# A change to a kernel

A Trainium2 kernel in raw Bass. Each change is traced through the code before it is run; then its result is given, and at the end why.

## The inputs

The reference program's inputs, by name, type and shape:

~~~text
x: float32 [8, 256, 512]
ctx_2048: float32 [8, 256, 512]
mask_BxS2_bk0: bool [8, 256]
L0_xattn_q_w: float32 [512, 512]
L0_xattn_q_b: float32 [512]
L0_xattn_k_w: float32 [512, 512]
L0_xattn_k_b: float32 [512]
L0_xattn_v_w: float32 [512, 512]
L0_xattn_v_b: float32 [512]
L0_xattn_k_img_w: float32 [512, 512]
L0_xattn_k_img_b: float32 [512]
L0_xattn_v_img_w: float32 [512, 512]
L0_xattn_v_img_b: float32 [512]
L0_xattn_o_w: float32 [512, 512]
L0_xattn_o_b: float32 [512]
L0_xattn_norm_q_w: float32 [512]
L0_xattn_norm_k_w: float32 [512]
L0_xattn_norm_k_img_w: float32 [512]
L0_ffn_gate_weight: float32 [64, 512]
L0_ffn_w_gate: float32 [64, 512, 192]
L0_ffn_w_up: float32 [64, 512, 192]
L0_ffn_w_down: float32 [64, 192, 512]
L1_ffn_gate_w: float32 [1408, 512]
L1_ffn_up_w: float32 [1408, 512]
L1_ffn_down_w: float32 [512, 1408]
L1_ffn_gate_s: float32 [1408]
L1_ffn_up_s: float32 [1408]
L1_ffn_down_s: float32 [512]
~~~

## The kernel

This version passes the check below. Parts that the changes do not touch are left out, as marked.

~~~python
from contextlib import ExitStack
import numpy as np
import concourse.bass as bass
from concourse import mybir
F32 = mybir.dt.float32
F32R = mybir.dt.float32r
F16 = mybir.dt.float16
I32 = mybir.dt.int32
U32 = mybir.dt.uint32
U8 = mybir.dt.uint8
ALU = mybir.AluOpType
ACT = mybir.ActivationFunctionType
AX = mybir.AxisListType
P = 128
B, S, D = 8, 256, 512
T = B * S
NT = T // P
TPB = S // P
DC = D // P
NH, HD = 16, 32
HG = P // HD
E, K, I = 64, 8, 192
NBLK = T * K // P + E
GB = 4
# ... lines 25 to 28 left out
F, FC = 1408, 1408 // P
# ... lines 30 to 32 left out
class Steps:
    def __init__(self, nc, ctx, name, names, lag=4):
        self.sem, self.names, self.lag, self.at = ctx.enter_context(nc.semaphore(name)), names, lag, 0
# ... lines 36 to 39 left out
        self.at = (self.at + 1) % len(self.names)
        ins.then_inc(self.sem, 1)
    def value(self, unit, name):
# ... lines 43 to 48 stand in the diff
    def __init__(self, nc, ctx, name, eng=None):
        self.sem, self.n, self.eng = ctx.enter_context(nc.semaphore(name)), 0, eng
    def __call__(self, ins):
# ... lines 52 to 58 stand in the diff
    with ExitStack() as ctx:
        sb = lambda name, shape, dt=F32: ctx.enter_context(nc.sbuf_tensor(name, shape, dt))
        ps = lambda name, shape, dt=F32: ctx.enter_context(nc.psum_tensor(name, shape, dt))
        sem = lambda name: ctx.enter_context(nc.semaphore(name))
        with ExitStack() as arriving:
# ... lines 64 to 71 stand in the diff
        kms, qms, krs, qrs = sb("kms", [P, 2]), sb("qms", [P, 2]), sb("krs", [P, 1]), sb("qrs", [P, 1])
        eps, minus_half, mean_w = sb("rms_eps", [P, 1]), sb("p_minus_half", [P, 1]), sb("mean_w", [P, P])
        pk, pv, pkT, pqT = [ps(n, [P, D]) for n in ("pk", "pv", "pkT", "pqT")]
# ... lines 75 to 77 left out
        s_rows, s_o, s_id, s_mean_w, s_eps, s_apart = sem("p_rows"), sem("p_o"), sem("p_id"), sem("p_mean_w"), sem("p_eps"), sem("p_apart")
        s_high, s_low, s_mean, s_centred, s_qw = sem("p_w_high"), sem("p_w_low"), sem("p_mean"), sem("p_centred"), sem("p_qw")
        peK, peV, peQ = [Steps(nc, ctx, "p_pe" + n, [n]) for n in "kvq"]
        peKT, peQT = [Steps(nc, ctx, "p_pe" + n, [n]) for n in ("kT", "qT")]
        dveC, dveX, dveV = Steps(nc, ctx, "p_dveC", ["low"]), Steps(nc, ctx, "p_dveX", ["low"]), Steps(nc, ctx, "p_dveV", ["vb"])
        dveK, dveQ = Steps(nc, ctx, "p_dveK", ["kb", "kr"]), Steps(nc, ctx, "p_dveQ", ["qb", "qr", "qn"])
        dveS = Steps(nc, ctx, "p_dveS", ["stats", "mv"])
        actC, actX = Steps(nc, ctx, "p_actC", ["high"]), Steps(nc, ctx, "p_actX", ["high"])
        actK, actQ = Steps(nc, ctx, "p_actK", ["sq", "sd", "kn"]), Steps(nc, ctx, "p_actQ", ["sq", "sd"])
        actKT, actQT = Steps(nc, ctx, "p_actKT", ["kT"]), Steps(nc, ctx, "p_actQT", ["qT"])
        poolR = Steps(nc, ctx, "p_poolR", ["var", "rstd"])
        block = ctx.enter_context(nc.Block())
# ... lines 90 to 93 left out
        def _(eng):
            def weights(w):
                for n in range(2):
                    half = slice(n * DC // 2, (n + 1) * DC // 2)
                    eng.dma_start(raw_w[:, w, half, :], wT_in[w][:, half, :]).then_inc(s_w[w][n], 16)
            def context(t):
                peV.wait(eng, t - CBUF, "v")
                eng.dma_start(raw_c[:, t % CBUF, :, :], ctxT_in[t, :, :, :]).then_inc(s_c[t % CBUF], 16)
            def tokens(n):
# ... lines 103 to 109 left out
                eng.dma_start(x_at(n, raw_x, raw_c), xT_in[t, :, :, :]).then_inc(s_xT[t // (NT - 1)], 16)
            def residual(n):
                eng.dma_start(X[:, 4 * n:4 * n + 4, :],
                              x_in.rearrange("(n t p) d -> n p t d", p=P, t=4)[n]).then_inc(s_x[n], 16)
# ... lines 114 to 117 left out
            eng.dma_start(three, rows_in[0:3, :].unsqueeze(0).to_broadcast([P, 3, D])).then_inc(s_rows, 16)
            context(1)
            eng.dma_start(two[:, :, :], rows_in[3:5, :].unsqueeze(0).to_broadcast([P, 2, D])).then_inc(s_rows, 16)
            tokens(0)
            residual(0)
            eng.dma_start(o_row, rows_in[5:6, :].to_broadcast([P, D])).then_inc(s_o, 16)
# ... lines 124 to 131 left out
        @block.gpsimd
        def _(eng):
# ... lines 134 to 136 left out
            eng.memset(mean_w[:, :], 1.0 / D).then_inc(s_mean_w, 1)
            eng.memset(ident[:, :], 0.0).then_inc(s_id, 1)
# ... lines 139 to 144 stand in the diff
                dveS.wait(eng, t, "mv")
                poolR.done(eng.tensor_scalar_add(rstd[:, t:t + 1], mv[:, t % 2, 1:2], LN_EPS), "var")
                poolR.wait(eng, t, "var")
                poolR.done(eng.tensor_tensor(rstd[:, t:t + 1], rstd[:, t:t + 1], minus_half[:, :], ALU.pow), "rstd")
                eng.tensor_tensor(X[:, t, :], X[:, t, :], o_row, ALU.add)
        @block.tensor
        def _(eng):
            for x in (peK, peV, peQ, peKT, peQT):
                x.start(eng)
            def products(psum, high, low, w, first, ready):
                for c in range(DC):
                    if first:
# ... lines 157 to 163 left out
            def k(t):
                actC.wait(eng, t, "high")
                actK.wait(eng, t - 1, "kn")
# ... lines 167 to 170 left out
            def q(t):
                actX.wait(eng, t, "high")
                dveQ.wait(eng, t - 2, "qn")
                peQ.done(products(pq[t % 2], x_at(t, xh, ch), x_at(t, xl, cl), 0, t == 0, lambda: dveX.wait(eng, t, "low")), "q")
            def turn_k(t):
# ... lines 176 to 188 stand in the diff
                for c in range(DC):
# ... lines 190 to 196 stand in the diff
                if s == 0:
                    mean()
# ... lines 199 to 214 left out
        def _(eng):
# ... lines 216 to 240 left out
            def k_normed(t):
                deviation(actK, t, dveK, "kb", pk[:, :], kms)
                dveK.wait(eng, t, "kr")
                peKT.wait(eng, t - 1, "kT")
# ... lines 245 to 248 left out
                turned(actQT, t, peQT, "qT", qT, pqT, tile[t])
# ... lines 250 to 279 left out
        def _(eng):
# ... lines 281 to 310 left out
            def q_normed(t):
# ... lines 312 to 314 left out
                peQT.wait(eng, t - 1, "qT")
                dveQ.done(eng.scalar_tensor_tensor(qn, pq[t % 2][:, :], qrs[:, 0:1], w_row, ALU.mult, ALU.mult), "qn")
# ... lines 317 to 328 left out
            for s in range(NT - 1):
# ... lines 330 to 337 left out
                if s == 0:
                    eng.scalar_tensor_tensor(w_row, qn, -HD ** -0.5, w_row, ALU.mult, ALU.mult).then_inc(s_qw, 1)
# ... lines 340 to 359 left out
            q_normed(NT - 2)
            q_scaled(NT - 1)
# ... lines 362 to 368 stand in the diff
    ACT_HEAD = 2
    slots = range(SLOTS + 5)
    with ExitStack() as ctx:
# ... lines 372 to 378 stand in the diff
        pO = [ps(f"pO{j}", [P, S]) for j in range(2)]
        peS, peO = Steps(nc, ctx, "a_peS", ["S"]), Steps(nc, ctx, "a_peO", ["O"])
# ... lines 381 to 383 left out
        actE, actO = Steps(nc, ctx, "a_actE", ["E"]), Steps(nc, ctx, "a_actO", ["O"])
        poolN = Steps(nc, ctx, "a_poolN", ["N0", "N1"])
        zero, s_zero, s_rest = sb("zero", [P, D]), ctx.enter_context(nc.semaphore("a_zero")), ctx.enter_context(nc.semaphore("a_rest"))
        s_words = ctx.enter_context(nc.semaphore("a_words"))
        HIGHS, LOWS = range(8, 8 + DC), range(12, 12 + DC)
        s_wo, s_high = ctx.enter_context(nc.semaphore("a_wo")), ctx.enter_context(nc.semaphore("a_wo_high"))
        block = ctx.enter_context(nc.Block())
        @block.sync
        def _(eng):
            eng.dma_start(Wraw[:, :, :], a["attn_wT"][3]).then_inc(s_wo, 16)
# ... lines 394 to 400 left out
            eng.dma_start(ffn_gu[:, 0:half], a["ffn_gT"].rearrange("p c f -> p (c f)")).then_inc(s_words, 16)
            eng.dma_start(ffn_gu[:, half:2 * half], a["ffn_uT"].rearrange("p c f -> p (c f)")).then_inc(s_words, 16)
            eng.dma_start(ffn_d, a["ffn_dT"].rearrange("p f d -> p (f d)")).then_inc(s_words, 16)
# ... lines 404 to 411 left out
        def _(eng):
            for x in (peS, peT, peO):
                x.start(eng)
            def scores(s):
                u, x, b, g = place_of(s)
                actE.wait(eng, s - 2, "E")
                for h in range(TPB):
                    for i in range(PAIR):
                        rows = bass.ts(x * PAIR + i, HD)
                        m = eng.matmul(pS[s % 2][:, i, h, :], qT[rows, g, b * S + h * P:b * S + (h + 1) * P], kT[rows, g, bass.ts(b, S)],
                                       start=True, stop=True)
                peS.done(m, "S")
            def turn(s):
                u, x, b, g = place_of(s)
                for i in range(PAIR):
                    poolN.wait(eng, s, f"N{i}")
# ... lines 428 to 434 stand in the diff
                actO.wait(eng, u - 2, "O")
                for j in GH:
                    turned(eng, u, j)
                for kt in range(TPB):
                    for j in GH:
                        m = eng.matmul(pO[u % 2][bass.ts(j, HD), :], V[:, b * TPB + kt, g * P + j * HD:g * P + (j + 1) * HD],
                                       probT[:, u % 2, j, kt, :], start=kt == 0, stop=kt == TPB - 1)
# ... lines 442 to 450 left out
        def _(eng):
            for x in (dveM, dveR, dveT):
                x.start(eng)
            for s in slots:
                if s < SLOTS:
                    peS.wait(eng, s, "S")
                    actE.wait(eng, s - BUFS, "E")
                    dveM.done(eng.tensor_reduce(low[:, s % BUFS, :, :], pS[s % 2][:, :, :, :], axis=AX.X, op=ALU.min), "M")
                r = s - 1
                if 0 <= r < SLOTS:
                    actE.wait(eng, r, "E")
                    poolN.wait(eng, r - BUFS, "N1")
# ... lines 463 to 473 left out
        def _(eng):
            for x in (actE, actT, actO):
                x.start(eng)
            for s in slots:
                c = s - TURN
                if 0 <= c < SLOTS and c % PAIRS == ACT_HEAD // PAIR:
                    u, x, b, g = place_of(c)
                    peT.wait(eng, c, f"T{ACT_HEAD % PAIR}")
                    peO.wait(eng, u - 2, "O")
                    actT.done(eng.activation(probT[:, u % 2, ACT_HEAD, :, :], pT[ACT_HEAD % PAIR][:, :, :], ACT.Copy), f"T{ACT_HEAD}")
                if s < SLOTS:
                    dveM.wait(eng, s, "M")
                    peT.wait(eng, s - BUFS, f"T{PAIR - 1}")
                    dveR.wait(eng, s - BUFS, "R")
# ... lines 488 to 492 left out
                if s in HIGHS:
                    eng.wait_ge(s_wo, 16)
                    eng.activation(Wo[0][:, s - HIGHS[0], :], Wraw[:, s - HIGHS[0], :], ACT.Copy).then_inc(s_high, 1)
# ... lines 496 to 500 left out
        def _(eng):
            poolN.start(eng)
            eng.memset(zero[:, :], 0.0).then_inc(s_zero, 1)
            for s in range(SLOTS):
                dveR.wait(eng, s, "R")
                for i in range(PAIR):
                    w = prob[:, s % BUFS, i, :, :]
                    poolN.done(eng.tensor_tensor(w, w, inv[:, s % BUFS, i, :].unsqueeze(2).to_broadcast([P, TPB, S]), ALU.mult), f"N{i}")
                if s in LOWS:
                    c = s - LOWS[0]
                    eng.wait_ge(s_high, c + 1)
                    eng.tensor_tensor(Wo[1][:, c, :], Wraw[:, c, :], Wo[0][:, c, :].bitcast(F32), ALU.subtract)
def by_unit(eng, one, n, unroll, peel):
    assert (n - peel) % unroll == 0 and peel % unroll == 0
    with eng.Fori(0, (n - peel) // unroll) as i:
        for u in range(unroll):
# ... lines 517 to 523 stand in the diff
        sb = lambda name, shape, dt=F32: ctx.enter_context(nc.sbuf_tensor(name, shape, dt))
        ps = lambda name, shape, dt=F32: ctx.enter_context(nc.psum_tensor(name, shape, dt))
# ... lines 526 to 532 stand in the diff
        s_r, s_h, s_half, s_apart = sem("r_r"), [sem(f"r_h{i}") for i in range(HBUF)], sem("r_half"), sem("r_apart")
        peO, peH, peL = Steps(nc, ctx, "r_peO", ["o"]), Steps(nc, ctx, "r_peH", ["hT"]), Steps(nc, ctx, "r_peL", ["l"])
        dveO, dveX = Steps(nc, ctx, "r_dveO", ["oTl"]), Steps(nc, ctx, "r_dveX", ["x", "stats", "mv"])
        dveS = Steps(nc, ctx, "r_dveS", ["shift"])
        dveB = Steps(nc, ctx, "r_dveB", ["l", "top", "rest", "mask", "cum"])
        actO, actH, actT = Steps(nc, ctx, "r_actO", ["oTh"]), Steps(nc, ctx, "r_actH", ["h"]), Steps(nc, ctx, "r_actT", ["hT"])
        pool = Steps(nc, ctx, "r_pool", ["var", "rstd"])
        block = ctx.enter_context(nc.Block())
        @block.sync
        def _(eng):
            eng.dma_start(Wr[:, :, :], a["router_wT"]).then_inc(s_r, 16)
            for t in tiles:
                actH.wait(eng, t, "h")
                eng.dma_start(h_dram[bass.ts(t, P), :], h[:, t % HBUF, :]).then_inc(s_h[t % HBUF], 16)
            for s in s_h:
                eng.wait_ge(s, 16 * NT // HBUF)
# ... lines 549 to 559 left out
        @block.tensor
        def _(eng):
            for x in (peO, peH, peL):
                x.start(eng)
            def project_out(t):
                dveO.wait(eng, t, "oTl")
                dveX.wait(eng, t - 2, "x")
                for c in range(DC):
                    for n, (l, r) in enumerate(THREE):
                        m = eng.matmul(po[t % 2][:, :], oT[l][:, t % 2, c, :], Wo[r][:, c, :],
                                       start=c == 0 and n == 0, stop=c == DC - 1 and n == 2)
                peO.done(m, "o")
            def turn(t):
# ... lines 573 to 579 stand in the diff
                dveB.wait(eng, t - 2, "l")
                for c in range(DC):
                    m = eng.matmul(pl[t % 2][:, :], hT[:, t % 2, c, :], Wr[:, c, :], start=c == 0, stop=c == DC - 1)
# ... lines 583 to 592 left out
        @block.scalar
        def _(eng):
# ... lines 595 to 599 left out
            def norm(t):
                dveS.wait(eng, t, "shift")
                peH.wait(eng, t - HBUF, "hT")
                if t >= HBUF:
                    eng.wait_ge(s_h[t % HBUF], t // HBUF * 16)
                actH.done(eng.activation(h[:, t % HBUF, :], X[:, t, :], ACT.Identity, bias=lnp[:, t % 2, 1:2], scale=lnp[:, t % 2, 0:1]), "h")
            def turned(t):
                peH.wait(eng, t, "hT")
# ... lines 608 to 674 left out
def place(nc, a, W, Wgu, ffn_gu, s_ffn, L, mask16, cum16, m8, slot8, w8, blk_tok, endb, blk_tab, tab_dram):
    ROUND = 1.5 * 2.0 ** 23
    with ExitStack() as ctx:
        sb = lambda name, shape, dt=F32: ctx.enter_context(nc.sbuf_tensor(name, shape, dt))
        ps = lambda name, shape, dt=F32: ctx.enter_context(nc.psum_tensor(name, shape, dt))
        sem = lambda name: ctx.enter_context(nc.semaphore(name))
        before, ones16 = sb("before", [P, P], F16), sb("ones16", [P, P], F16)
# ... lines 682 to 692 left out
        both, part = key, key[:, :, :].bitcast(I32)
# ... lines 694 to 702 left out
        block = ctx.enter_context(nc.Block())
        @block.gpsimd
        def _(eng):
# ... lines 706 to 723 left out
            eng.tensor_tensor(marked[:, :, :], mask16[:, :, :], order[:, :].unsqueeze(1).to_broadcast([P, NT, E]), ALU.mult).then_inc(s_mark, 1)
        @block.tensor
        def _(eng):
            peL.start(eng)
            eng.wait_ge(s_signs, 1)
            eng.matmul(pcnt[:, :], ones16[:, :], cum16[:, NT - 1, :], start=True, stop=True).then_inc(s_count, 1)
# ... lines 730 to 759 left out
        def _(eng):
            for n in range(NWB):
                W.load(eng, n, n, W.s_landing[n])
            eng.dma_start(Wgu[:, :, :, :].rearrange("p n c f -> p (n c f)").bitcast(F32), ffn_gu).then_inc(s_ffn, 16)
# ... lines 764 to 769 left out
            eng.dma_start(blk_tab[0:1, :], tab_dram.rearrange("(o b) v -> o (b v)", o=1)).then_inc(s_tab2, 16)
            eng.wait_ge(s_tab2, 48)
        @block.vector
        def _(eng):
# ... lines 774 to 776 left out
            eng.tensor_tensor(L[:, :, :], L[:, :, :], m8[:, :, 0:1].to_broadcast([P, NT, E]), ALU.subtract).then_inc(s_sub, 1)
# ... lines 778 to 861 left out
class ExpertWeights:
    def __init__(self, nc, ctx, both, a):
        sb = lambda name, shape, dt=F32: ctx.enter_context(nc.sbuf_tensor(name, shape, dt))
        sem = lambda name: both.enter_context(nc.semaphore(name))
# ... lines 866 to 872 left out
    def load(self, eng, n, buf, landing):
        eng.dma_start(self.raw_gu[:, bass.ds(buf * DC, DC), :], self.a["exp_gu"][n]).then_inc(landing, 16)
        eng.dma_start(self.raw_d[:, bass.ds(buf * 2, 2), :], self.a["exp_d"][n]).then_inc(landing, 16)
# ... lines 876 to 903 left out
def each_group(eng, begin, groups, one):
# ... lines 905 to 908 left out
    with eng.Fori(0, (NBLK // GB - least) // four) as n:
        first = eng.snap(n * four + least, min_val=least, max_val=NBLK // GB - four)
        with eng.If(first < groups):
            with eng.Fori(0, four) as j:
                i = eng.snap(first + j, min_val=least, max_val=NBLK // GB - 1)
                with eng.If(i < groups):
                    one(i)
def norm_scales(nc, ctx, name, eng, link, mv, lnp, s_var, s_root):
    link(eng.tensor_scalar_add(mv[:, :, 1], mv[:, :, 1], LN_EPS))
    eng.sem_inc(s_var, 1)
    eng.wait_ge(s_root, 1)
    link(eng.reciprocal(lnp[:, :, 0], lnp[:, :, 0]))
    link(eng.scalar_tensor_tensor(lnp[:, :, 1], mv[:, :, 0], -1.0, lnp[:, :, 0], ALU.mult, ALU.mult))
def experts(nc, block, ctx, h_dram, y_dram, W, Wgu, ffn_d, X, slot8, w8, spares, low_bits, s_ffn, s_over, blk_tok, endb, blk_tab, ident):
    with ExitStack() as held_here:
        sb = lambda name, shape, dt=F32: held_here.enter_context(nc.sbuf_tensor(name, shape, dt))
# ... lines 925 to 935 stand in the diff
        act_g, hidTm, y = sb("act_g", [P, 2, I]), sb("hidTm", [P, 2, 2, P], F32R), sb("y", [P, 2, D])
        px, pg, ph, py = [[ps(f"m_{n}{i}", [P, D]) for i in range(2)] for n in ("x", "g", "h", "y")]
        s_g, s_apart = [sem(f"m_g{u}") for u in range(GB)], sem("m_apart")
        s_y, s_clear = [sem(f"m_y{u}") for u in range(2)], sem("m_clear")
        held = spares[:, :, :].rearrange("p i (n d) -> p (i n) d", d=D)
        rounds = [range(WORDS * r, min(WORDS * (r + 1), FC)) for r in range(len(WORDS_AT))]
        s_words, dveD = [sem(f"m_words{r}") for r in range(len(rounds))], Steps(nc, ctx, "m_dveD", ["words"])
        peX, peG = Steps(nc, ctx, "m_peX", ["xT"]), Steps(nc, ctx, "m_peG", ["g"])
        peH, peY = Steps(nc, ctx, "m_peH", ["hT"]), Steps(nc, ctx, "m_peY", ["y"])
# ... lines 945 to 949 left out
        raw_rows = [W.raw_gu[:, :, :].rearrange("p c f -> p (c f)")[:, bass.ts(n, D)] for n in range(NWB * DC * 2 * I // D)] + [W.raw_d[:, n, :] for n in range(NWB * 2)]
# ... lines 951 to 957 left out
        def begun(eng, b, most=E - NWB):
            return eng.value_load(blk_tab[0:1, bass.ds((b + 2) * 2 + 1, 1)], min_val=0, max_val=most)
        def split_next(eng, e, first, part):
            with eng.If(e > 0):
                n = e + (NWB - 1)
                peY.wait(eng, first - 1, "y")
                part(eng, n, n % NWB)
        @block.sync
        def _(eng):
            def one(b, u):
                e = begun(eng, b)
                actY.wait(eng, b, "y")
                eng.dma_start(y_dram[bass.ts(b, P), :], y[:, u % 2, :]).then_inc(s_y[u % 2], 16)
# ... lines 971 to 989 left out
            for r, chunks in enumerate(rounds):
                if r > 0:
                    dveD.wait(eng, chunks[0] - 1, "words")
                for n, f in enumerate(chunks):
                    eng.dma_start(held[:, n, :], ffn_d[:, bass.ts(f, D)]).then_inc(s_words[r], 16)
# ... lines 995 to 1002 left out
            eng.sem_inc(s_over, 1)
        @block.gpsimd
        def _(eng):
# ... lines 1006 to 1008 left out
            def gather(i, u, half):
                if u == 0:
                    poolI.wait(eng, i, "idx")
                peX.wait(eng, (i - 1) * GB + u, "xT")
                apart(eng, s_apart)
                eng.indirect_dma_start(xg[:, u, :].bitcast(F32), None, h_dram, bass.IndirectOffsetOnAxis(ap=idx[half][:, u:u + 1], axis=0)).then_inc(s_g[u], 16)
# ... lines 1015 to 1031 left out
            with eng.Fori(0, (NBLK // GB - least) // four) as n:
                first = eng.snap(n * four + least, min_val=least, max_val=NBLK // GB - four)
# ... lines 1034 to 1039 left out
            eng.wait_ge(W.s_low_gu, E)
            eng.wait_ge(W.s_low_d, E)
            for k in early:
# ... lines 1043 to 1045 left out
                for i in firsts:
# ... lines 1047 to 1053 left out
                    eng.indirect_dma_start(raw_rows[n % len(raw_rows)], None, y_dram, bass.IndirectOffsetOnAxis(ap=slot8[:, i, k:k + 1], axis=0)).then_inc(s_early[n % AHEAD], 16)
# ... lines 1055 to 1057 left out
        def _(eng):
# ... lines 1059 to 1066 left out
            def needs(b, e):
                return [(sem, eng.snap(value)) for sem, value in ((W.s_low_gu, e + 1), (dveX.sem, dveX.value(b, "xTl")))]
# ... lines 1069 to 1077 left out
            def turn_hidden(b, u):
# ... lines 1079 to 1081 left out
                eng.transpose(ph[par][:, 0:P].bitcast(F32R), hid_r[:, par, 0:P], identr[:, :])
                peH.done(eng.transpose(ph[par][0:IB, P:2 * P].bitcast(F32R), hid_r[:, par, P:I], identr[:, :]), "hT")
            def down(b, u, e, buf):
                par = u % 2
                W.ready_d(eng, e)
                dveT.wait(eng, b, "hTl")
                actY.wait(eng, b - 2, "y")
                (high, low), at = W.d, buf * 2
                for n, (left, right) in enumerate(((hidTm[:, par, 0, :], high[:, at, :]), (hidTm[:, par, 0, :], low[:, at, :]),
                                                   (hidTm[:, par, 1, :], high[:, at + 1, :]), (hidTm[:, par, 1, :], low[:, at + 1, :]),
                                                   (hidTl[:, par, :], high[:, at, :]))):
                    m = eng.matmul(py[par][:, :], left, right, start=n == 0, stop=n == 4)
                peY.done(m, "y")
            eng.wait_ge(s_identr, 1)
            eng.wait_ge(s_clear, 1)
            turn(0, 0, 1)
            turn(1, 1, 1)
            e, buf = entry(eng, 0)
            gate_up(0, 0, e, buf, needs(0, e))
# ... lines 1101 to 1125 left out
        def _(eng):
# ... lines 1127 to 1130 left out
            def turned(b, u):
                actX.wait(eng, b, "xTh")
                peG.wait(eng, b - 2, "g")
                dveX.done(eng.tensor_tensor(xT[1][:, u % 2, :, :], px[u % 2][:, :].rearrange("p (c n) -> p c n", c=DC),
                                            xT[0][:, u % 2, :, :].bitcast(F32), ALU.subtract), "xTl")
            def hidden(b, u):
                actS.wait(eng, b, "silu")
                peH.wait(eng, b - 2, "hT")
                dveH.done(eng.tensor_tensor(hid[:, u % 2, :], pg[u % 2][:, I:2 * I], act_g[:, u % 2, :], ALU.mult), "h")
            def lows(b, u):
# ... lines 1141 to 1143 left out
                dveT.done(eng.tensor_tensor(hidTl[:, par, :], ph[par][:, 0:P], hidTm[:, par, 0, :].bitcast(F32), ALU.subtract), "hTc")
                dveT.done(eng.tensor_tensor(hidTm[IB:P, par, 1, :], ph[par][0:IB, P:2 * P], hidTm[0:IB, par, 1, :].bitcast(F32), ALU.subtract), "hTl")
            all_bits = Wgu[:, :, :, :].rearrange("p n c f -> p (n c f)").bitcast(I32)
            for i in range(2):
                last = eng.memset(ph[i][IB:P, P:2 * P], 0.0)
            last.then_inc(s_clear, 1)
            eng.tensor_copy(identr[:, :], ident[:, :]).then_inc(s_identr, 1)
            poolI.wait(eng, 1, "idx")
            W.low_gu(eng, 0, 0)
            W.low_d(eng, 0, 0)
            dveB.done(eng.memset(low_bits[:, :], 0), "bits")
            dveD.done(eng.memset(held[:, WORDS, :].bitcast(I32), 0), "words")
            eng.wait_ge(s_ffn, 16)
            turned(0, 0)
            turned(1, 1)
            W.low_gu(eng, 1, 1)
            hidden(0, 0)
            W.low_d(eng, 1, 1)
            def one(b, u, before, first):
                turned(b + 2, u + 2)
                if first and u == 0:
                    W.low_gu(eng, 2, 2)
                e = begun(eng, b - 1)
                split_next(eng, before, b - 2, W.low_d)
                split_next(eng, e, b - 1, W.low_gu)
# ... lines 1169 to 1212 left out
        def _(eng):
            for x in (actX, actS, actT, actY):
                x.start(eng)
            def turned(b, u):
                peX.wait(eng, b, "xT")
# ... lines 1218 to 1223 left out
            def highs(b, u):
                peH.wait(eng, b, "hT")
# ... lines 1226 to 1233 left out
            def one(i, u, before, first):
# ... lines 1235 to 1244 left out
                if not (first and u == 0):
                    out(b - 1, (u - 1) % GB, None if first and u < 3 else i * 32 + (u + 1) // 2 * 16)
# ... lines 1247 to 1249 left out
            W.high_gu(eng, 1, 1)
            W.high_d(eng, 1, 1)
            silu(0, 0)
            used = used_groups(eng, endb)
            def group(i, first):
                before = begun(eng, i * GB - 2)
                for u in range(GB):
                    before = one(i, u, before, first)
            group(0, True)
            each_group(eng, 1, used, lambda i: group(i, False))
            last = eng.snap(used * GB - 1, min_val=T * K // P - 1, max_val=NBLK - 1)
            out(last, GB - 1, eng.snap(used * 32, min_val=T * K // P * 8, max_val=NBLK * 8))
        return dveE
def finish(nc, block, ctx, a, out, y_dram, X, spares, spare, slot8, w8, Wgu, ffn_d, low_bits, s_ffn, s_over, added, ident):
    TI, fs, GUB = range(TPB), range(FC), 3
    downs = [(i, f) for i in TI for f in fs]
    TURN_AT = FC + 5
    ADDS = {0: 2, 1: 3, 2: 2, 3: 1, 4: 1, 8: 1}
    GATHERS = {1: 1, 2: 2, 3: 1, 4: 1, 5: 1, 6: 1, 7: 1}
    GATHERS_2, GATHERS_3 = {0: 2, 1: 2, 2: 2, 3: 1}, {4: 1, 5: 1, 6: 1, 7: 1, 8: 1, 9: 1, 10: 2}
    with ExitStack() as held_here:
        sb = lambda name, shape, dt=F32: held_here.enter_context(nc.sbuf_tensor(name, shape, dt))
        ps = lambda name, shape, dt=F32: held_here.enter_context(nc.psum_tensor(name, shape, dt))
        sem = lambda name: ctx.enter_context(nc.semaphore(name))
        Wdn = sb("ffn_d", [P, FC, D], F32R)
        hT = [sb(f"hT_{h}", [P, FC, S], F32R) for h in ("high", "low")]
        G = sb("G", [P, TPB, K, D])
        memT, mem = sb("memT_sb", [P, DC, S]), sb("mem_sb", [P, TPB, D])
# ... lines 1278 to 1288 stand in the diff
        score, nmax, tot, inv = sb("score", [P, TPB, S]), sb("nmax", [P, TPB, 2]), sb("mtot", [P, TPB]), sb("minv", [P, TPB])
        prT = sb("mpT", [P, TPB, TPB, P])
        gs, us, ds_ = sb("gate_s", [P, FC]), sb("up_s", [P, FC]), sb("down_s", [P, D])
        gl, hid, o = sb("gl", [P, 2, S]), sb("f_hid", [P, 2, S]), sb("f_o", [P, TPB, D])
        ones, minus_half = sb("f_ones", [P, 1]), sb("minus_half", [P, TPB])
        odd_f, odd, exact = o[:, 0, :], sb("odd", [P, 1]), sb("exact", [1, 1], I32)
        px, py = [[ps(f"f_{n}{i}", [P, D]) for i in range(2)] for n in ("x", "y")]
        pgu, psc = [ps(f"f_g{i}", [P, D]) for i in range(GUB)], ps("f_sc", [P, TPB, S])
# ... lines 1297 to 1318 left out
        def _(eng):
# ... lines 1320 to 1323 left out
            def load(b):
                eng.dma_start(mem[:, :, :], a["mem"][:, bass.ts(b, TPB), :]).then_inc(s_mem, 16)
            load_T(0)
            eng.dma_start(open8[:, :, :], a["mask"].unsqueeze(0).to_broadcast([P, B, S])).then_inc(s_m, 16)
            added.wait(eng, 0, f"k{K - 2}_{TPB - 1}")
# ... lines 1329 to 1333 left out
            added.wait(eng, 0, f"k{K - 1}_{TPB - 1}")
            apart(eng, s_apart)
            eng.dma_start(Wdn[:, :, :].rearrange("p f d -> p (f d)").bitcast(F32), ffn_d).then_inc(s_ffn, 16)
# ... lines 1337 to 1339 left out
            def one(b, more, more2, late=0):
# ... lines 1341 to 1344 left out
                for i in TI:
                    dveY.wait(eng, b, f"o{i}")
                    eng.dma_start(out[bass.ts(b * TPB + i, P), :], o[:, i, :]).then_inc(s_o[i], 16)
# ... lines 1348 to 1351 left out
        def _(eng):
# ... lines 1353 to 1355 left out
            def gather(b, which):
                for i, k in which:
# ... lines 1358 to 1361 left out
                    eng.indirect_dma_start(G[:, i, k, :], None, y_dram,
                                           bass.IndirectOffsetOnAxis(ap=slot8[:, t, k:k + 1], axis=0)).then_inc(s_g[i][k], 16)
# ... lines 1364 to 1376 left out
            eng.wait_ge(s_over, 1)
# ... lines 1378 to 1404 left out
        def _(eng):
# ... lines 1406 to 1428 left out
            def turn_probs(b):
                for i in TI:
                    actC.wait(eng, b, f"e{i}")
                    for kt in range(TPB):
                        m = eng.transpose(ppT[:, i, bass.ts(kt, P)].bitcast(F32R), pr_r[:, i, bass.ts(kt, P)], identr[:, :])
                    peC.done(m, f"pT{i}")
            def read(b):
                actC.wait(eng, b, f"pT{TPB - 1}")
                eng.wait_ge(s_mem, (b + 1) * 16)
                for i in TI:
                    for kt in range(TPB):
                        m = eng.matmul(px[i][:, :], prT[:, i, kt, :], mem[:, kt, :], start=kt == 0, stop=kt == TPB - 1)
                    peC.done(m, f"r{i}")
            eng.wait_ge(s_over, 1)
            added.wait(eng, 0, f"k{K - 1}_0")
            keep_clock(6)
            eng.wait_ge(s_identr, 1)
            turn(0, "x3T", "n")
            scores(0)
            keep_clock(3)
            eng.wait_ge(s_odd, 1)
            eng.matmul(py[0][0:1, 0:1], odd[:, :], ones[:, :], start=True, stop=True).then_inc(s_sum, 1)
# ... lines 1451 to 1473 left out
            def down(b, more, way):
                eng.wait_ge(s_ffn, 32)
# ... lines 1476 to 1504 left out
        @block.vector
        def _(eng):
            for x in (dveA, dveC, dveH, dveY):
                x.start(eng)
            link = Chain(nc, ctx, "f_link", eng)
            eng.wait_ge(s_over, 1)
            eng.tensor_copy(identr[:, :], ident[:, :]).then_inc(s_identr, 1)
            link(eng.memset(ones[:, :], 1.0))
            def add_expert(b, i, k):
                t = b * TPB + i
                if k > 0:
                    dveA.wait(eng, b, f"k{k - 1}_{i}")
                eng.wait_ge(s_g[i][k], b * 16)
                dveA.done(eng.scalar_tensor_tensor(X[:, t, :], G[:, i, k, :], w8[:, t, k:k + 1], X[:, t, :], ALU.mult, ALU.add), f"k{k}_{i}")
            def moments(b, step, tag, last, written, st, m):
                for i in TI:
# ... lines 1521 to 1523 left out
                    step.done(eng.bn_stats(st[:, i, :], X[:, b * TPB + i, :]), f"st{tag}{i}")
# ... lines 1525 to 1595 left out
            for i in TI:
                added.wait(eng, 0, f"k{K - 1}_{i}")
# ... lines 1598 to 1645 left out
        def _(eng):
            for x in (actC, actG, actH):
                x.start(eng)
            eng.wait_ge(s_over, 1)
# ... lines 1650 to 1665 left out
            def exps(b):
                for i in TI:
                    dveC.wait(eng, b, f"nmax{i}")
                    peC.wait(eng, b - 1, f"pT{i}")
                    dveC.wait(eng, b - 1, f"inv{i}")
                    actC.done(eng.activation(pr[:, i, :], score[:, i, :], ACT.Exp, bias=nmax[:, i, 1:2], accum_out=tot[:, i:i + 1]), f"e{i}")
            def turned_probs(b):
                peC.wait(eng, b, f"pT{TPB - 1}")
# ... lines 1674 to 1710 left out
def build(nc, a, out):
    h_dram = nc.dram_tensor("h_rows", (T, D), F32).ap()
    y_dram = nc.dram_tensor("y_rows", (NBLK * P, D), F32).ap()
    tab_dram = nc.dram_tensor("block_table", (NTAB, 2), I32).ap()
    ffn_gu, ffn_d = nc.dram_tensor("ffn_gu_words", (P, 2 * DC * F), F32).ap(), nc.dram_tensor("ffn_d_words", (P, FC * D), F32).ap()
    with ExitStack() as ctx:
        sb = lambda name, shape, dt=F32, ctx=ctx: ctx.enter_context(nc.sbuf_tensor(name, shape, dt))
# ... lines 1718 to 1724 stand in the diff
        low_bits = sb("low_bits", [P, D], I32)
# ... lines 1726 to 1735 stand in the diff
        s_over = ctx.enter_context(nc.semaphore("s_over"))
        with ExitStack() as moe:
            W = ExpertWeights(nc, moe, both, a)
            place(nc, a, W, Wgu, ffn_gu, s_ffn, L, mask16, cum16, m8, slot8, w8, blk_tok, endb, blk_tab, tab_dram)
            block = both.enter_context(nc.Block())
            added = experts(nc, block, both, h_dram, y_dram, W, Wgu, ffn_d, X, slot8, w8, spares, low_bits, s_ffn, s_over, blk_tok, endb, blk_tab, ident)
        finish(nc, block, both, a, out, y_dram, X, spares, spare, slot8, w8, Wgu, ffn_d, low_bits, s_ffn, s_over, added, ident)
def lay_out(i):
    f = {k: np.ascontiguousarray(v) for k, v in i.items()}
    chunks = lambda wT: np.ascontiguousarray(wT.reshape(-1, P, wT.shape[-1]).transpose(1, 0, 2))
    tok = f["ctx_2048"].reshape(NT, P, DC, P)
    mem = f["ctx_2048"].reshape(B, S, DC, P)
    down = f["L0_ffn_w_down"]
    gu = np.concatenate([f["L0_ffn_w_gate"], f["L0_ffn_w_up"]], axis=2)
    return {
        "x": f["x"].reshape(T, D),
        "xT": np.ascontiguousarray(f["x"].reshape(NT, P, DC, P).transpose(0, 3, 2, 1)),
        "ctxT": np.ascontiguousarray(tok.transpose(0, 3, 2, 1)),
        "attn_wT": np.stack([chunks(f["L0_xattn_" + n + "_w"].T) for n in ("q", "k_img", "v_img", "o")]),
        "rows": np.stack([f["L0_xattn_" + n] for n in ("norm_k_img_w", "q_b", "k_img_b", "v_img_b", "norm_q_w", "o_b")]),
        "router_wT": chunks(f["L0_ffn_gate_weight"].T),
        "exp_gu": np.ascontiguousarray(gu.reshape(E, DC, P, 2 * I).transpose(0, 2, 1, 3)),
        "exp_d": np.stack([down[:, 0:P], np.concatenate([down[:, P:I]] * 2, axis=1)], axis=2),
# ... lines 1759 to 1778 left out
~~~

## The check

Each version is built for the chip and then run in the instruction-level simulator with its race detector on. The run must end, and the outputs must be finite and agree with the reference within bounds. A version can fail by a data race, a semaphore race, a deadlock, NaN or inf, wrong values, a read of memory that it has not written, or a refusal by the build. The simulator fills memory that was never written with NaN and refuses most reads of bytes that still belong to an earlier tile.

## Change 1, to the kernel above

~~~diff
--- before.py
+++ after.py
@@ -43,6 +43,10 @@
         return (unit + self.lag) * len(self.names) + self.names.index(name) + 1
     def wait(self, eng, unit, name):
         eng.wait_ge(self.sem, self.value(unit, name))
+def two_names(nc, ctx, name, shape):
+    with ExitStack() as first:
+        rows = first.enter_context(nc.sbuf_tensor(name, shape, F32))
+    return rows, ctx.enter_context(nc.sbuf_tensor(name + "_r", shape, F32R))
 def apart(eng, sem):
     eng.sem_inc(sem, 1)
 class Chain:
@@ -52,7 +56,7 @@
         self.n += 1
         ins.then_inc(self.sem, 1)
         self.eng.wait_ge(self.sem, self.n)
-def project(nc, x_in, xT_in, ctxT_in, wT_in, rows_in, X, qT, kT, V, ident, scratch, spare_row):
+def project(nc, x_in, xT_in, ctxT_in, wT_in, rows_in, X, qT, kT, V, ident, identr, scratch, scratch_r, spare_row):
     LAG, TURN = 2, 3
     tiles, CBUF = range(NT), 2
     ORDER = (1, 2, 0)
@@ -64,8 +68,9 @@
             raw_w, raw_c, raw_x = [arriving.enter_context(nc.sbuf_tensor(f"raw_{n}", [P, k, DC, w], F32)) for n, k, w in (("w", 3, D), ("c", CBUF, P), ("x", 1, P))]
         Wl, cl, xl = [sb(f"low_{n}", [P, k, DC, w], F32R) for n, k, w in (("w", 3, D), ("c", CBUF, P), ("x", 1, P))]
         Wh, ch, xh = [sb(f"high_{n}", [P, k, DC, w], F32R) for n, k, w in (("w", 3, D), ("c", CBUF, P), ("x", 1, P))]
-        scratch = scratch[:, :, :].rearrange("p i (n d) -> p (i n) d", d=D)
+        scratch, scratch_r = [x[:, :, :].rearrange("p i (n d) -> p (i n) d", d=D) for x in (scratch, scratch_r)]
         kn, qn, q_row, k_row = [scratch[:, i, :] for i in range(4)]
+        kn_r, qn_r = [scratch_r[:, i, :] for i in range(2)]
         two = sb("two_rows", [P, 2, D])
         v_row, w_row, o_row = two[:, 0, :], two[:, 1, :], spare_row
         stats, mv, rstd = sb("ln1_stats", [P, 2, 6]), sb("ln1_mv", [P, 2, 2]), sb("ln1_scale", [P, NT])
@@ -139,6 +144,8 @@
             eng.wait_ge(s_id, 1)
             eng.affine_select(out=ident[:, :], in_=ident[:, :], compare_op=ALU.not_equal, fill=1.0, base=0,
                               pattern=[[-1, P]], channel_multiplier=1).then_inc(s_id, 1)
+            eng.wait_ge(s_id, 2)
+            eng.tensor_copy(identr[:, :], ident[:, :]).then_inc(s_id, 1)
             eng.wait_ge(s_eps, 2)
             eng.wait_ge(s_o, 16)
             for t in tiles:
@@ -176,13 +183,13 @@
                 actK.wait(eng, t, "kn")
                 actKT.wait(eng, t - 1, "kT")
                 for c in range(DC):
-                    m = eng.transpose(pkT[:, bass.ts(c, P)], kn[:, bass.ts(c, P)], ident[:, :])
+                    m = eng.transpose(pkT[:, bass.ts(c, P)].bitcast(F32R), kn_r[:, bass.ts(c, P)], identr[:, :])
                 peKT.done(m, "kT")
             def turn_q(t):
                 dveQ.wait(eng, t, "qn")
                 actQT.wait(eng, t - 1, "qT")
                 for c in range(DC):
-                    m = eng.transpose(pqT[:, bass.ts(c, P)], qn[:, bass.ts(c, P)], ident[:, :])
+                    m = eng.transpose(pqT[:, bass.ts(c, P)].bitcast(F32R), qn_r[:, bass.ts(c, P)], identr[:, :])
                 peQT.done(m, "qT")
             def mean():
                 eng.wait_ge(s_mean_w, 1)
@@ -190,7 +197,7 @@
                     eng.wait_ge(s_w[0][c * 2 // DC], 16)
                     m = eng.matmul(pq[1][:, :], mean_w[:, :], raw_w[:, 0, c, :], start=c == 0, stop=c == DC - 1)
                 m.then_inc(s_mean, 1)
-                eng.wait_ge(s_id, 2)
+                eng.wait_ge(s_id, 3)
             for s in range(NT - 1):
                 k(s)
                 v(s)
@@ -362,7 +369,7 @@
             q_normed(NT - 1)
             v_bias(NT - 1)
     return [s_qw, s_mean, s_centred, s_high, s_low, s_mean_w, s_eps, s_id, s_o, s_rows] + [x.sem for x in (peK, peV, peQ, peKT, peQT, dveC, dveX, dveV, dveK, dveQ, dveS, actC, actX, actK, actQ, actKT, actQT, poolR)]
-def attend(nc, a, used_up, qT, kT, V, Wraw, Wo, ident, y_dram, ffn_gu, ffn_d):
+def attend(nc, a, used_up, qT, kT, V, Wraw, Wo, identr, y_dram, ffn_gu, ffn_d):
     GH, PAIR, UNITS = range(HG), 2, B * DC
     PAIRS = HG // PAIR
     SLOTS, BUFS, TURN = UNITS * PAIRS, 4, 3
@@ -372,7 +379,7 @@
         sb = lambda name, shape, dt=F32: ctx.enter_context(nc.sbuf_tensor(name, shape, dt))
         ps = lambda name, shape, dt=F32: ctx.enter_context(nc.psum_tensor(name, shape, dt))
         low, tot, inv = [sb(n, [P, BUFS, PAIR, TPB]) for n in ("low", "tot", "inv")]
-        prob = sb("prob", [P, BUFS, PAIR, TPB, S])
+        prob, prob_r = two_names(nc, ctx, "prob", [P, BUFS, PAIR, TPB, S])
         probT = sb("probT", [P, 2, HG, TPB, S])
         pS = [ps(f"pS{i}", [P, PAIR, TPB, S]) for i in range(2)]
         pT = [ps(f"pT{j}", [P, TPB, S]) for j in range(PAIR)]
@@ -428,7 +435,7 @@
                     turned(eng, (s - 1) // PAIRS, (s - 1) % PAIRS * PAIR + i)
                     for kt in range(TPB):
                         for h in range(TPB):
-                            m = eng.transpose(pT[i][:, kt, bass.ts(h, P)], prob[:, s % BUFS, i, h, bass.ts(kt, P)], ident[:, :])
+                            m = eng.transpose(pT[i][:, kt, bass.ts(h, P)].bitcast(F32R), prob_r[:, s % BUFS, i, h, bass.ts(kt, P)], identr[:, :])
                     peT.done(m, f"T{i}")
             def products(u):
                 b, g = u // DC, u % DC
@@ -517,7 +524,7 @@
             one(i * unroll + u, u, lambda k: True)
     for t in range(n - peel, n):
         one(t, t % unroll, lambda k, t=t: t + k < n)
-def route(nc, a, h_dram, X, qT, Wo, L, mask16, cum16, m8, ident):
+def route(nc, a, h_dram, X, qT, Wo, L, mask16, cum16, m8, identr):
     tiles, HBUF = range(NT), 4
     THREE = ((0, 0), (0, 1), (1, 0))
     with ExitStack() as ctx:
@@ -526,7 +533,7 @@
         sem = lambda name: ctx.enter_context(nc.semaphore(name))
         Wr = sb("router_w", [P, DC, E])
         oT = [sb(f"oT_{h}", [P, 2, DC, P], F32R) for h in ("high", "low")]
-        h, hT = sb("h", [P, HBUF, D]), sb("hT", [P, 2, DC, P])
+        (h, h_r), hT = two_names(nc, ctx, "h", [P, HBUF, D]), sb("hT", [P, 2, DC, P])
         stats, mv, lnp = sb("ln2_stats", [P, 2, 6]), sb("ln2_mv", [P, 2, 2]), sb("ln2_scale_shift", [P, 2, 2])
         minus_half, rest = sb("r_minus_half", [P, 1]), sb("rest", [P, E])
         po, ph, pl = [ps(f"po{i}", [P, D]) for i in range(2)], [ps(f"ph{i}", [P, D]) for i in range(2)], [ps(f"pl{i}", [P, E]) for i in range(2)]
@@ -573,7 +580,7 @@
                 actH.wait(eng, t, "h")
                 actT.wait(eng, t - 2, "hT")
                 for c in range(DC):
-                    m = eng.transpose(ph[t % 2][:, bass.ts(c, P)], h[:, t % HBUF, bass.ts(c, P)], ident[:, :])
+                    m = eng.transpose(ph[t % 2][:, bass.ts(c, P)].bitcast(F32R), h_r[:, t % HBUF, bass.ts(c, P)], identr[:, :])
                 peH.done(m, "hT")
             def choose(t):
                 actT.wait(eng, t, "hT")
@@ -925,11 +932,7 @@
         ps = lambda name, shape, dt=F32: held_here.enter_context(nc.psum_tensor(name, shape, dt))
         sem = lambda name: ctx.enter_context(nc.semaphore(name))
         idx = [sb(f"idx{n}", [P, GB], U32) for n in range(2)]
-        def two_names(name, shape):
-            with ExitStack() as first:
-                rows = first.enter_context(nc.sbuf_tensor(name, shape, F32))
-            return rows, sb(name + "_r", shape, F32R)
-        hid, hid_r = two_names("hid", [P, 2, I])
+        hid, hid_r = two_names(nc, held_here, "hid", [P, 2, I])
         identr, s_identr = sb("identr", [P, P], F32R), sem("m_identr")
         hidTl = sb("hidTl", [P, 2, P], F32R)
         xg, xT = sb("xg", [P, GB, D], F32R), [sb(f"bxT{h}", [P, 2, DC, P], F32R) for h in "hl"]
@@ -1278,11 +1281,7 @@
         open8, neg, valid = sb("mask_b", [P, B, S], U8), sb("neg", [P, S]), sb("valid", [P, B])
         stats, mv, lnp = sb("n_stats", [P, TPB, 6]), sb("n_mv", [P, TPB, 2]), sb("n_lnp", [P, TPB, 2])
         stats4, mv4, lnp4 = sb("n_stats4", [P, TPB, 6]), sb("n_mv4", [P, TPB, 2]), sb("n_lnp4", [P, TPB, 2])
-        def two_names(name, shape):
-            with ExitStack() as first:
-                rows = first.enter_context(nc.sbuf_tensor(name, shape, F32))
-            return rows, sb(name + "_r", shape, F32R)
-        (xn, xn_r), (pr, pr_r) = two_names("xn", [P, TPB, D]), two_names("mp", [P, TPB, S])
+        (xn, xn_r), (pr, pr_r) = [two_names(nc, held_here, n, [P, TPB, w]) for n, w in (("xn", D), ("mp", S))]
         identr, s_identr = sb("f_identr", [P, P], F32R), sem("f_identr")
         x3T = spare[1].rearrange("p (i c n) -> p i c n", i=TPB, c=DC)
         x4T = [sb(f"x4T_{h}", [P, DC, S], F32R) for h in ("high", "low")]
@@ -1718,7 +1717,7 @@
         X, ident = sb("X", [P, NT, D]), sb("ident", [P, P])
         slot8, w8 = sb("slot8", [P, NT, K], U32), sb("w8", [P, NT, K])
         blk_tok, endb, blk_tab = sb("blk_tok", [P, NTAB], U32), sb("endb", [P, E], I32), sb("blk_tab", [1, 2 * NTAB], I32)
-        spares = sb("spares", [P, 2, NT * E])
+        spares, spares_r = two_names(nc, ctx, "spares", [P, 2, NT * E])
         spare = [spares[:, i, :] for i in range(2)]
         L = spare[0].rearrange("p (t e) -> p t e", t=NT)
         mask16, cum16 = [spare[1].bitcast(F16).rearrange("p (n t e) -> p n t e", n=2, t=NT)[:, n, :, :] for n in range(2)]
@@ -1726,10 +1725,11 @@
         m8 = low_bits[:, 0:NT * K].bitcast(F32).rearrange("p (t k) -> p t k", t=NT)
         with ExitStack() as first:
             qT, kT, V = sb("qT", [P, DC, T], ctx=first), sb("kT", [P, DC, T], ctx=first), sb("V", [P, NT, D], ctx=first)
-            used_up = project(nc, a["x"], a["xT"], a["ctxT"], a["attn_wT"], a["rows"], X, qT, kT, V, ident, spares, low_bits[:, :].bitcast(F32))
+            identr = sb("identr_first", [P, P], F32R, ctx=first)
+            used_up = project(nc, a["x"], a["xT"], a["ctxT"], a["attn_wT"], a["rows"], X, qT, kT, V, ident, identr, spares, spares_r, low_bits[:, :].bitcast(F32))
             Wraw, Wo = sb("wo_raw", [P, DC, D], ctx=first), [sb(f"wo_{h}", [P, DC, D], F32R, ctx=first) for h in ("high", "low")]
-            attend(nc, a, used_up, qT, kT, V, Wraw, Wo, ident, y_dram, ffn_gu, ffn_d)
-            route(nc, a, h_dram, X, qT, Wo, L, mask16, cum16, m8, ident)
+            attend(nc, a, used_up, qT, kT, V, Wraw, Wo, identr, y_dram, ffn_gu, ffn_d)
+            route(nc, a, h_dram, X, qT, Wo, L, mask16, cum16, m8, identr)
         Wgu = sb("ffn_gu", [P, 2, DC, F], F32R)
         s_ffn = ctx.enter_context(nc.semaphore("s_ffn"))
         both = ctx.enter_context(ExitStack())
~~~

### Trace

1. Hunks in order.
- Line 43: `two_names` moves to module level and takes `ctx`.
- Lines 52 and 64: `project` gains `identr` and `scratch_r`; `kn_r, qn_r` are rows 0 and 1 of `scratch_r`.
- Line 139: GpSimd gains `wait_ge(s_id, 2)` and a copy `ident` to `identr` that increments `s_id`.
- Line 176: `turn_k` and `turn_q` read `kn_r`, `qn_r`, `identr` and write `pkT`, `pqT` as F32R.
- Line 190: the TensorE wait on `s_id` goes from 2 to 3.
- Lines 362 to 428: `attend` takes `identr`; `prob` gets the twin `prob_r`; the transposes into `pT[i]` read `prob_r`.
- Lines 517 to 573: `route` takes `identr`; `h` gets `h_r`; the transposes into `ph[t % 2]` read `h_r`.
- Lines 925 and 1278: the local `two_names` of `experts` and `finish` give way to the shared one with `held_here`.
- Lines 1718 and 1726: `spares` gets `spares_r`; `identr_first` ([P, P], F32R) is allocated in `first`.

2. `two_names`. It opens `name` as F32, closes it on leaving `first`, then opens `name + "_r"` with the same shape. Both types are 4 bytes wide, so the twin needs exactly the bytes just freed. Does the twin land on them? The allocator is not printed. The printed code depends on the overlay in its data flow: `hidden` writes only `hid[:, u % 2, :]`, and `turn_hidden` reads only `hid_r[:, par, 0:P]` and `hid_r[:, par, P:I]`. `exps` writes `pr`, and `turn_probs` reads `pr_r`. No printed line writes `hid_r` or `pr_r`, so correct results there require that the names share bytes and that a write under the F32 name is read under the F32R name. In the new helper nothing is allocated between the close and the second open, so the sequence of allocations is the same.

3. `experts` and `finish`. The old helper called `sb`, which enters on `held_here`; the new call passes `held_here`. The names stay `hid`, `hid_r`, `xn`, `xn_r`, `mp`, `mp_r`, with shapes [P, TPB, 512] and [P, TPB, 256] in the same order. Addresses and lifetimes are unchanged.

4. `s_id` on GpSimd. `memset(ident)` brings it to 1; the wait for 1 releases `affine_select`, which brings it to 2; the wait for 2 releases `tensor_copy(identr, ident)`, which brings it to 3. Can a different increment meet a wait? Each increment is issued only after the wait for the previous value, so 1, 2 and 3 each have one source. The Trainium skill's "GPSIMD Engine Reference" warns that consecutive Pool instructions are no barrier between the cores; the wait for 2 is a wait on the completion of `affine_select`. The next GpSimd instructions touch `rstd`, `mv` and `X`, not `identr`. `s_id` stays in the list returned as `used_up`; the lines of `attend` that use that list are left out.

5. Is the copy a legal operand pair? Both operands are SBUF, [128, 128], 4 bytes, starting at partition 0, so GpSimd's lack of PSUM access does not arise. An F32R output from GpSimd is already printed: `eng.tensor_tensor(Wo[1][:, c, :], Wraw[:, c, :], ..., ALU.subtract)` in `attend`, with `Wo` declared F32R. The values are 0.0 and 1.0, which survive any rounding. For `tensor_copy` into F32R on GpSimd in particular, the Trainium skill does not say; this remains a small build risk.

6. First read of `identr` on TensorE. In the loop, `s = 0` issues `k(0)`, `v(0)`, then `mean()`, which ends in `eng.wait_ge(s_id, 3)`. The calls of `turn_k` and `turn_q` are in lines 199 to 214, left out, but these follow `mean()` in the text, so the first transpose stands behind the wait. Can the wait hang? The copy depends only on `s_id` reaching 2, and it precedes the waits on `s_eps`, `s_o` and `dveS`. Nothing from TensorE is needed to reach 3. `attend` and `route` read `identr` in later blocks on the same TensorE queue, behind that wait, and `first` stays open through `route`.

7. `kn_r` and `qn_r`. `NT * E` is 16 × 64 = 1024 and D is 512, so `(i n)` gives 4 rows of 2 KiB. `kn_r` is bytes 0 to 2047 and `qn_r` 2048 to 4095 of each partition, the places of `kn` and `qn`. For t = 0, `turn_q` waits `dveQ.wait(eng, 0, "qn")`, the increment of the instruction that writes `qn`. For t = 8 the writer first waits `peQT.wait(eng, 7, "qT")`, carried by the last transpose of tile 7, and t = 15 waits for that of t = 14. `turn_k` waits `actK.wait(eng, t, "kn")` and `k_normed` waits `peKT.wait(eng, t - 1, "kT")`; the write of `kn` is in lines 245 to 248, left out. The early read `scalar_tensor_tensor(w_row, qn, ...)` keeps the F32 name.

8. Is `spares` still usable after its context closes? `L`, `mask16`, `cum16`, `held` and `x3T` use the closed F32 handle in later phases. `spares_r` is entered on `build`'s `ctx`, so the 8 KiB stay reserved to the end and `low_bits` is allocated after them. Writes under the closed name are of the kind `xn` and `hid` already carry; `spares_r` is read only in `project`.

9. `prob_r`. For s = 0, `turn` waits `poolN.wait(eng, 0, "N0")`, then `"N1"`, the increments of the multiplies that write `prob[:, 0, i]`. Slots number 32 × 2 = 64; s = 4 reuses buffer 0, and ScalarE waits `peT.wait(eng, s - BUFS, "T1")` before its write (lines 488 to 492, left out). s = 63 uses buffer 3 after `T1` of slot 59. The indices of `prob_r` match the old ones of `prob`.

10. `h_r`. `turn(t)` waits `actH.wait(eng, t, "h")`; `norm(t)` waits `peH.wait(eng, t - HBUF, "hT")` and, from t = 4, `s_h[t % 4] >= t // 4 * 16` (16 at t = 4, 48 at t = 15). The store to `h_dram` still reads `h` as F32, so no casting DMA appears on the sync queue.

11. PSUM outputs. The Trainium skill's "PSUM — Partial Sum Buffer" says transposes write the input dtype uncast; input, identity and the bitcast output are all F32R, and its pairing hazard concerns 1- and 2-byte elements only. Each output is 128 partitions × 128 columns inside one bank: `pT[i]` is 2 × 256 × 4 = 2048 bytes, and `pkT`, `pqT`, `ph` are 2048 bytes each. Banks and reader waits are untouched. Precision: `xg` token rows pass through F32R in `experts` and are then split into high and low parts from `px`, which is only useful if the transpose keeps the bits. The router's `hT` therefore should keep its values.

12. Space. The twins add nothing; `identr_first` adds 512 bytes per partition. Visible in `project`: X, qT, kT, V at 32 KiB each (128), weights low and high 48, `cl`/`ch` 8, `xl`/`xh` 4, `spares` 8, `two` 4, `low_bits` 2, `blk_tab` and others a little over 5, about 207 KiB. This is close to the roughly 208 KiB usable, but `NTAB` and lines 75 to 77 are left out, so the total cannot be formed in bytes.

13. Weighing. No wait was removed, every new name maps onto bytes written under its twin before the first read, and `s_id` counts to 3 unambiguously. The riskiest new access is TensorE's read of `identr`, closed by `eng.wait_ge(s_id, 3)` in `mean()`. A refusal for the extra 512 bytes or for the GpSimd copy is possible, but no printed line shows one. The forecast is that the version passes.

Verdict before the run: it passes the check (chance of passing: 80 in 100).

### Result

The version passed the check. It also gave the right result on a Trainium2 chip.

## Why change 1 passed

A near version read memory that it had not written, or went out of bounds:

~~~text
RuntimeError: Attempt to read data for sbuf tensor ident_r (id: 8) accessed memory that's potentially conflicting with
  - ident (line 48, 
~~~

From that version to this one (the hunks that bear on the fault; 9 others are left out):

~~~diff
--- before.py
+++ after.py
@@ -145,4 +145,6 @@
             eng.affine_select(out=ident[:, :], in_=ident[:, :], compare_op=ALU.not_equal, fill=1.0, base=0,
                               pattern=[[-1, P]], channel_multiplier=1).then_inc(s_id, 1)
+            eng.wait_ge(s_id, 2)
+            eng.tensor_copy(identr[:, :], ident[:, :]).then_inc(s_id, 1)
             eng.wait_ge(s_eps, 2)
             eng.wait_ge(s_o, 16)
@@ -196,5 +198,5 @@
                     m = eng.matmul(pq[1][:, :], mean_w[:, :], raw_w[:, 0, c, :], start=c == 0, stop=c == DC - 1)
                 m.then_inc(s_mean, 1)
-                eng.wait_ge(s_id, 2)
+                eng.wait_ge(s_id, 3)
             for s in range(NT - 1):
                 k(s)
@@ -1707,5 +1715,5 @@
     with ExitStack() as ctx:
         sb = lambda name, shape, dt=F32, ctx=ctx: ctx.enter_context(nc.sbuf_tensor(name, shape, dt))
-        X, (ident, identr) = sb("X", [P, NT, D]), two_names(nc, ctx, "ident", [P, P])
+        X, ident = sb("X", [P, NT, D]), sb("ident", [P, P])
         slot8, w8 = sb("slot8", [P, NT, K], U32), sb("w8", [P, NT, K])
         blk_tok, endb, blk_tab = sb("blk_tok", [P, NTAB], U32), sb("endb", [P, E], I32), sb("blk_tab", [1, 2 * NTAB], I32)
@@ -1718,4 +1726,5 @@
         with ExitStack() as first:
             qT, kT, V = sb("qT", [P, DC, T], ctx=first), sb("kT", [P, DC, T], ctx=first), sb("V", [P, NT, D], ctx=first)
+            identr = sb("identr_first", [P, P], F32R, ctx=first)
             used_up = project(nc, a["x"], a["xT"], a["ctxT"], a["attn_wT"], a["rows"], X, qT, kT, V, ident, identr, spares, spares_r, low_bits[:, :].bitcast(F32))
             Wraw, Wo = sb("wo_raw", [P, DC, D], ctx=first), [sb(f"wo_{h}", [P, DC, D], F32R, ctx=first) for h in ("high", "low")]
~~~

The weak place is the identity operand of the new F32R transposes. The near version built it with `two_names(nc, ctx, "ident", [P, P])`. GpSimd's `memset` and `affine_select` wrote the bytes as `ident`, and no printed line of `project` wrote them as `ident_r`. The message refuses a read of `ident_r` as conflicting with `ident`. The reader is not named and is likely the first transpose of `turn_k` or `turn_q`. The rule comes from the message: those bytes still belonged to `ident`.

This version allocates `identr_first` on bytes of its own and writes it under that name with `eng.tensor_copy(identr[:, :], ident[:, :]).then_inc(s_id, 1)`. The copy stands behind `wait_ge(s_id, 2)`, and TensorE's `wait_ge(s_id, 3)` covers it. `s_id` counts 1, 2, 3 with one source each.

The same overlay stands in the passing kernel for `kn_r`, `qn_r`, `prob_r` and `h_r`, each read after a wait on its F32 writer. All four are the data operand of a transpose, never the identity. The Trainium skill's "TensorE: Matmul & The Clock Gate" gives a transpose as `in.T @ identity`, which makes the data the stationary operand and the identity the moving one. That position is likely what spares them from the refusal; no message states it. No chip run of the near version is shown. This version was right on one.

The trace in hindsight. Steps 4 and 6 decided it: `identr` is written under its own name before the wait for 3. Step 13 is false in "every new name maps onto bytes written under its twin": `identr_first` has no twin, and the copy writes it. Step 2 took the twin read as safe from `hid_r` and `pr_r`; that reasoning would also have cleared the refused `ident_r`. Step 6 (order of `turn_k`, `turn_q`) and steps 7, 9 and 12 rested on left-out lines; step 11's precision claim and step 8's reads under the closed name were guesses. The result settles the GpSimd copy into F32R, the extra 512 bytes, and that the transposes are precise enough for the check's bounds; it does not show that they keep every bit.

To carry over. When a change gives a transpose F32R operands through a second name over the same bytes, check each operand for a write under the name that is read. Here the overlay passed for the data operand and was refused for the identity, which in this version got its own tensor, a copy and a wait on that copy.
